# A change to a kernel

A Trainium2 kernel in raw Bass. Each change is traced through the code before it is run; then its result is given, and at the end why.

## The inputs

From the reference program:

~~~python
kernel_name = 'mk_decoder_postln_d4_seqx_r8_f991a1'
~~~

The reference program's inputs, by name, type and shape:

~~~text
x: float32 [4, 512, 128]
ctx_1024: float32 [4, 154, 128]
mask_BxSxS2_fk1: float32 [4, 512, 154]
L0_attn_Wq: float32 [128, 128]
L0_attn_bq: float32 [128]
L0_attn_Wk: float32 [128, 128]
L0_attn_bk: float32 [128]
L0_attn_Wv: float32 [128, 128]
L0_attn_bv: float32 [128]
L0_attn_dist_emb: float32 [255, 8]
L0_attn_Wo: float32 [128, 128]
L0_attn_bo: float32 [128]
L0_attn_ln_gamma: float32 [128]
L0_attn_ln_beta: float32 [128]
L0_xattn_w_q: float32 [16, 128, 64]
L0_xattn_w_k: float32 [16, 128, 64]
L0_xattn_w_v: float32 [16, 128, 64]
L0_xattn_w_o: float32 [16, 64, 128]
L0_ffn_w1: float32 [512, 128]
L0_ffn_conv_w: float32 [512, 1, 3]
L0_ffn_conv_b: float32 [512]
L0_ffn_w2: float32 [128, 512]
L1_attn_W_Q: float32 [512, 128]
L1_attn_W_K: float32 [512, 128]
L1_attn_W_V: float32 [512, 128]
L1_attn_W_g_w: float32 [512, 128]
L1_attn_W_g_b: float32 [512]
L1_attn_W_O: float32 [128, 512]
L1_attn_decay_log: float32 [8]
L1_xattn_Wq: float32 [128, 128]
L1_xattn_bq: float32 [128]
L1_xattn_Wk: float32 [128, 128]
L1_xattn_bk: float32 [128]
L1_xattn_Wv: float32 [128, 128]
L1_xattn_bv: float32 [128]
L1_ffn_router_w: float32 [8, 128]
L1_ffn_experts_bias: float32 [8]
L1_ffn_w1: float32 [8, 128, 256]
L1_ffn_w3: float32 [8, 128, 256]
L1_ffn_w2: float32 [8, 256, 128]
L1_ffn_sw1: float32 [1, 128, 256]
L1_ffn_sw3: float32 [1, 128, 256]
L1_ffn_sw2: float32 [1, 256, 128]
L2_attn_W_qkv: float32 [128, 384]
L2_attn_b_qkv: float32 [384]
L2_attn_W_out: float32 [128, 128]
L2_attn_b_out: float32 [128]
L2_xattn_Wq_c: float32 [128, 128]
L2_xattn_bq_c: float32 [128]
L2_xattn_Wk_s: float32 [128, 128]
L2_xattn_bk_s: float32 [128]
L2_xattn_Wv_s: float32 [128, 128]
L2_xattn_bv_s: float32 [128]
L2_xattn_Wq_s: float32 [128, 128]
L2_xattn_bq_s: float32 [128]
L2_xattn_Wk_c: float32 [128, 128]
L2_xattn_bk_c: float32 [128]
L2_xattn_Wv_c: float32 [128, 128]
L2_xattn_bv_c: float32 [128]
L2_xattn_Wg: float32 [128, 256]
L2_xattn_bg: float32 [128]
L2_ffn_Wg: float32 [128, 8]
L2_ffn_W1: float32 [8, 128, 256]
L2_ffn_W2: float32 [8, 256, 128]
L3_attn_Wqkv: float32 [128, 384]
L3_attn_Wo: float32 [128, 128]
L3_ffn_wg: float32 [32, 128]
L3_ffn_w1: float32 [32, 128, 128]
L3_ffn_w2: float32 [32, 128, 128]
L3_ffn_w3: float32 [32, 128, 128]
L3_ffn_sw1: float32 [128, 128]
L3_ffn_sw2: float32 [128, 128]
L3_ffn_sw3: float32 [128, 128]
~~~

## The kernel

This version passes the check below. Parts that the changes do not touch are left out, as marked.

~~~python
from contextlib import ExitStack, contextmanager
import concourse.bass as bass
from concourse import mybir
F32 = mybir.dt.float32
BF16 = mybir.dt.bfloat16
I32 = mybir.dt.int32
ALU = mybir.AluOpType
ACT = mybir.ActivationFunctionType
AX = mybir.AxisListType
P = 128
BATCH = 4
SEQ = 512
DIM = 128
TILES = BATCH * SEQ // P
TPB = SEQ // P
# ... lines 16 to 36 left out
def add_and_norm(nc, k, name):
    with layer(nc) as sem, nc.Block() as block:
# ... lines 39 to 76 left out
        def _(pe):
            for b in range(BATCH):
                pe.wait_ge(x_ready, b + 1)
                for t in range(TPB):
                    mm = nc.tensor.transpose(k.ps[:, b, t * P:(t + 1) * P], k.x[:, b * TPB + t, :], k.ident[:])
                mm.then_inc(x_turned, 1)
        @block.scalar
        def _(act):
            for b in range(BATCH):
                act.wait_ge(x_turned, b + 1)
                nc.scalar.copy(k.xT[:, b * SEQ:(b + 1) * SEQ], k.ps[:, b, :])
SCRATCH = 42000
def first_max(nc, step, out, values, desc, top, tmp):
    n, e = values.shape[1], values.shape[2]
    wide = top.unsqueeze(2).to_broadcast([P, n, e])
    step(nc.vector.tensor_reduce(top, values, AX.X, ALU.max))
    step(nc.vector.tensor_tensor(tmp, values, wide, ALU.is_equal))
    step(nc.vector.tensor_tensor(tmp, tmp, desc.unsqueeze(1).to_broadcast([P, n, e]), ALU.mult))
    step(nc.vector.tensor_reduce(top, tmp, AX.X, ALU.max))
    step(nc.vector.tensor_tensor(out, tmp, wide, ALU.is_equal))
def experts(nc, k, name, n, weights, gated_unit, func, scratch):
    cols = 384 if gated_unit else 256
    with layer(nc) as sem, nc.Block() as block:
# ... lines 100 to 112 left out
        def _(sp):
            def load(e, s, again=True):
                if again:
                    sp.wait_ge(y_summed, 4 * e - 2)
                sp.dma_start(w[:, s:s + 1, :], weights[bass.ds(e, 1), :, :].rearrange("e p c -> p e c")).then_inc(slot_loaded[s], 16)
# ... lines 118 to 171 left out
        def _(dve):
# ... lines 173 to 177 left out
            def add(u, e, c):
                dve.wait_ge(y_summed, u + 3)
                for t in range(TPB):
                    row = c * TPB + t
                    ins = nc.vector.scalar_tensor_tensor(out=k.y[:, row, :], in0=k.ps[:, 4 + c % 2, t * P:(t + 1) * P],
                                                         scalar=k.gates[:, row, bass.ds(e, 1)], in1=k.y[:, row, :],
# ... lines 184 to 196 left out
def l0_attn(nc, k):
# ... lines 198 to 205 left out
    def take(n):
        at[0] += n
        return k.scratch[:, at[0] - n:at[0]]
# ... lines 209 to 232 left out
    with layer(nc) as sem, nc.Block() as block:
# ... lines 234 to 283 left out
        def _(pe):
# ... lines 285 to 288 left out
            def spread_q(tile, hg, it, half):
                pe.wait_ge(qexp_taken, it * 2 + half + 1)
                for h in range(4):
                    mm = nc.tensor.matmul(k.ps[:, 7, h * P:(h + 1) * P], qrep[:, hg * HG + half * 4 + h, :], k.xT[:, bass.ds(tile * P, P)], start=True, stop=True)
                mm.then_inc(qexp_ready, 1)
            def spread_k(b, hg, n, bank=7):
                if bank == 7:
                    pe.wait_ge(kexp_taken, b * H + (hg * HG + n + 1))
                nc.tensor.matmul(k.ps[:, bank, :], krep[:, hg * HG + n, :], k.xT[:, bass.ds(b * SEQ, SEQ)], start=True, stop=True).then_inc(kexp_ready, 1)
            def rows_of(b, t, it, base, n):
# ... lines 299 to 302 left out
                nc.tensor.matmul(k.ps[:, n % 2, :], qhead[:, n, :, :], kT[:, bass.ds(b * SEQ, SEQ)], start=True, stop=False)
                nc.tensor.matmul(k.ps[:, n % 2, :], qexp[:, n, :, :], rel_q[:, bass.ds(t * (-P) + (511 - n * NI), SEQ)], start=False, stop=True).then_inc(a_ready, 1)
# ... lines 305 to 312 left out
            def turn(base, h):
                pe.wait_ge(probs_ready, base + h + HG + 1)
                pe.wait_ge(turned_copied, base + h - 1)
                for r in range(TPB):
                    mm = nc.tensor.transpose(k.ps[:, 4 + h % 2, r * P:(r + 1) * P], probs[:, h, r * P:(r + 1) * P], k.ident[:])
# ... lines 318 to 352 left out
            for b in range(BATCH + 1):
# ... lines 354 to 357 left out
                if b:
                    pe.wait_ge(proj_copied, b)
                    for t in range(TPB):
                        mm = nc.tensor.transpose(k.ps[:, (b - 1) % 2 * 4 + 3, t * P:(t + 1) * P], vT[:, (b - 1) % 2, t * P:(t + 1) * P], k.ident[:])
# ... lines 362 to 394 left out
            for b in range(BATCH):
                for t in range(TPB):
                    mm = nc.tensor.transpose(k.ps[:, b, t * P:(t + 1) * P], o[:, b * TPB + t, :], k.ident[:])
# ... lines 398 to 404 left out
        def _(pool):
            nc.gpsimd.memset(v9[:, :, :, 8:9], 1.0).then_inc(ones_set, 1)
            def mask_q(at, hg):
                nc.gpsimd.tensor_tensor(qhead, qT[:, bass.ds(at, P)].rearrange("p (n i) -> p n i", i=NI).unsqueeze(3).to_broadcast([P, LB, NI, HG]),
                                        k.headmask[:, hg * HG:(hg + 1) * HG].unsqueeze(1).unsqueeze(1).to_broadcast([P, LB, NI, HG]), ALU.mult).then_inc(qhead_ready, 1)
            def window(t):
                nc.gpsimd.tensor_tensor(rel_t, rel_k[:, bass.ds(t * P + NI - 1, REL)], k.ones[:, 0:1].to_broadcast([P, REL]), ALU.mult).then_inc(rel_ready, 1)
            def stage_v(tile):
                nc.gpsimd.tensor_tensor(v_b.rearrange("p t h d -> p (t h d)"), v9[:, bass.ds(tile, TPB), :, :].rearrange("p t h d -> p (t h d)"), k.ones[:, 0:1].to_broadcast([P, TPB * H * 9]), ALU.mult).then_inc(v_staged, 1)
# ... lines 414 to 441 left out
        def _(act):
# ... lines 443 to 445 left out
            def copy_rows(base, b32, n, before):
# ... lines 447 to 451 left out
                nc.scalar.copy(a_rows[:, n % 4, :], k.ps[:, n % 2, :]).then_inc(a_copied, 1)
# ... lines 453 to 468 left out
            for b in range(BATCH):
# ... lines 470 to 476 left out
                nc.scalar.copy(v9[:, b * TPB:(b + 1) * TPB, :, 0:8], k.ps[:, b % 2 * 4 + 3, :].rearrange("p (t h d) -> p t h d", t=TPB, h=H)).then_inc(v_copied, 1)
# ... lines 478 to 483 left out
            for b in range(BATCH):
                act.wait_ge(o_turned, b + 1)
                nc.scalar.copy(oT[:, b * SEQ:(b + 1) * SEQ], k.ps[:, b, :]).then_inc(oT_copied, 1)
        @block.vector
        def _(dve):
# ... lines 489 to 507 left out
            def find_max(hg, it, base):
                dve.wait_ge(b_added, base + HG + 2)
                for half in range(2):
                    part = top[:, hg, half * 4:half * 4 + 4]
                    nc.vector.tensor_reduce(part, score[:, hg, half * 4:half * 4 + 4, :], AX.X, ALU.max, negate=True).then_inc(dve_step, 1)
# ... lines 513 to 518 left out
            def divide(tile, hg, it, base):
                dve.wait_ge(heads_summed, base + HG)
                sums = k.ps[:, 6, 0:HG * 9].rearrange("p (h d) -> p h d", h=HG)
                nc.vector.reciprocal(rinv.unsqueeze(2), sums[:, :, 8:9]).then_inc(rinv_ready, 1)
                dve.wait_ge(rinv_ready, it)
                nc.vector.tensor_tensor(o[:, bass.ds(tile, 1), hg * 64:(hg + 1) * 64].rearrange("p o (h d) -> p (o h) d", h=HG), sums[:, :, 0:8], rinv.unsqueeze(2).to_broadcast([P, HG, 8]), ALU.mult).then_inc(o_ready, 1)
# ... lines 525 to 567 left out
    with layer(nc) as sem, nc.Block() as block:
# ... lines 569 to 580 left out
        def _(dve):
# ... lines 582 to 584 left out
            step(nc.vector.tensor_reduce(stat[:, 0, :], y3[:], AX.X, ALU.add))
# ... lines 586 to 588 left out
            step(nc.vector.tensor_reduce(stat[:, 1, :], sq, AX.X, ALU.add))
# ... lines 590 to 602 left out
def l0_xattn(nc, k):
# ... lines 604 to 608 left out
    def take(n):
        at[0] += n
        return k.scratch[:, at[0] - n:at[0]]
# ... lines 612 to 620 left out
    with layer(nc) as sem, nc.Block() as block:
# ... lines 622 to 674 left out
        def _(act):
            for n in range(PAIRS):
# ... lines 677 to 679 left out
                nc.scalar.copy(kT[:, n % 2, :].rearrange("p (c m) -> p c m", c=2), k.ps[:, 0:2, 0:HALF]).then_inc(kT_copied, 1)
            for g in range(4):
                act.wait_ge(vwo_ready, g + 1)
                nc.scalar.copy(vwo[:, g * 512:(g + 1) * 512].rearrange("p (n r d) -> p r n d", n=2, r=2), k.ps[:, 6:8, 0:256].rearrange("p r (n d) -> p r n d", n=2)).then_inc(vwo_copied, 1)
            for j in range(1, 4 * 2 * BATCH, 2):
                g, c = divmod(j, 2 * BATCH)
                act.wait_ge(values_ready, j + 1)
                nc.scalar.copy(values[:, c, 4 * g:4 * g + 4, :], k.ps[:MH, j % 4, :].rearrange("p (h d) -> p h d", h=4)).then_inc(values_copied[1], 1)
# ... lines 688 to 705 left out
    with layer(nc) as sem, nc.Block() as block:
# ... lines 707 to 718 left out
        y_taken = sem("l0x_y_taken")
# ... lines 720 to 726 left out
        def _(pe):
            pe.sem_inc(probs_turned, NB)
            pe.sem_inc(heads_summed, NB)
            def make_scores(b, it, base, t, u):
# ... lines 731 to 733 left out
                for h in range(U):
                    mm = nc.tensor.matmul(k.ps[:, 2 * (u % 2) + h // 2, (h % 2) * MEM:(h % 2 + 1) * MEM], xtile[:, t % 2, :], keys[:, U * u + h, bass.ds(b * MEM, MEM)], start=True, stop=True)
                mm.then_inc(scores_ready, 1)
            def turn(base, u):
# ... lines 738 to 740 left out
                for c in range(2 * U):
                    mm = nc.tensor.transpose(k.ps[:MH, 4 + c // 4, (c % 4) * P:(c % 4 + 1) * P], probs[:, g, c // 2, (c % 2) * MH:(c % 2 + 1) * MH], k.ident[:])
                mm.then_inc(probs_turned, 1)
            def sum_heads(b, it, base, t, g):
                pe.wait_ge(turned_copied, base + (g + 1))
                if g == 0:
                    pe.wait_ge(y_taken, it)
                for c in range(2 * U):
                    mm = nc.tensor.matmul(y_bank(t), probsT[:, g, c, :], values[:, bass.ds(b * 2 + c % 2, 1), U * g + c // 2, :],
# ... lines 750 to 771 left out
        def _(pool):
            pool.sem_inc(y_taken, 2)
# ... lines 774 to 779 left out
        def _(act):
            act.sem_inc(turned_copied, NB)
            def stage_x(b, t):
                nc.scalar.copy(xtile[:, t % 2, :], k.xT[:, bass.ds(b * SEQ + t * P, P)]).then_inc(x_staged, 1)
            def exp(base, u):
                act.wait_ge(max_ready, base + u + 1)
                for h in range(U):
                    ins = nc.scalar.activation(probs[:, u, h, :], probs[:, u, h, :], ACT.Exp, bias=ntop[:, u, h:h + 1], accum_out=rsum[:, u, h:h + 1])
                ins.then_inc(exp_ready, 1)
            def copy_turned(base, u):
                g = (u - 3) % NB
                act.wait_ge(probs_turned, base + (u + 2))
                act.wait_ge(heads_summed, base + (u - 2))
                nc.scalar.copy(probsT[:, g].rearrange("p (n c) l -> p n (c l)", n=2), k.ps[:MH, 4:6, :]).then_inc(turned_copied, 1)
            def take_y(it, base, t):
                act.wait_ge(heads_summed, base + NB)
                nc.scalar.copy(k.y[:, bass.ds(it - 1, 1), :], y_bank(t).unsqueeze(1)).then_inc(y_taken, 1)
            def tile(b, t, first=False):
                it = b * TPB + t
                base = it * UNITS
                for u in range(UNITS):
                    if u == 0 and t == 0:
                        stage_x(b, 0)
                    if u == 1 and t + 1 < TPB:
                        stage_x(b, t + 1)
                    if u == 3 or not first:
                        copy_turned(base, u)
                    exp(base, u)
                if not first:
                    take_y(it, base, (t - 1) % TPB)
            for t in range(TPB):
                tile(0, t, first=(t == 0))
            with act.Fori(1, BATCH) as b:
                for t in range(TPB):
                    tile(b, t)
            for u in range(3):
                copy_turned(TILES * UNITS, u)
            take_y(TILES, TILES * UNITS, TPB - 1)
        @block.vector
        def _(dve):
            nc.vector.tensor_scalar(negm, mask, -1.0, NEG, ALU.add, ALU.mult).then_inc(negm_ready, 1)
            dve.wait_ge(negm_ready, 1)
            dve.sem_inc(masked, 2)
            def find_max(it, u):
                m4 = four(probs[:, u])
                base = it * UNITS
                dve.wait_ge(scores_ready, base + u + 1)
                dve.wait_ge(probs_turned, base + u + 1)
                nc.vector.tensor_tensor(m4, scores(u), mask[:, bass.ds(it, 1), :].unsqueeze(1).to_broadcast([P, 2, 2, MEM]), ALU.mult).then_inc(masked, 1)
                dve.wait_ge(masked, base + u + 3)
                nc.vector.tensor_tensor(m4, m4, negm[:, bass.ds(it, 1), :].unsqueeze(1).to_broadcast([P, 2, 2, MEM]), ALU.add).then_inc(lowered, 1)
                dve.wait_ge(lowered, base + u + 1)
                nc.vector.tensor_reduce(ntop[:, u], probs[:, u], AX.X, ALU.max, negate=True).then_inc(max_ready, 1)
            def invert(base, u):
                dve.wait_ge(exp_ready, base + u)
                g = (u - 1) % NB
                nc.vector.reciprocal(rsum[:, g], rsum[:, g]).then_inc(rinv_ready, 1)
            find_max(0, 0)
            for u in range(1, UNITS):
                find_max(0, u)
                invert(0, u)
            with dve.Fori(1, TILES) as it:
                for u in range(UNITS):
                    find_max(it, u)
                    invert(it * UNITS, u)
            invert(TILES * UNITS, 0)
def l0_ffn(nc, k):
    F = 512
    FC = F // P
    ROUND = 1.5 * 2.0 ** 23
    at = [0]
    def take(n, dt=F32):
        at[0] += n
        s = k.scratch[:, at[0] - n:at[0]]
        return s if dt == F32 else s.bitcast(dt)
    w1 = take(F)
    taps = take(3 * F).rearrange("p (t f) -> p t f", t=3)
    convb = take(F)
    w2 = take(FC * DIM)
    w1tap = take(3 * F).rearrange("p (t f) -> p t f", t=3)
    w2q = take(FC * DIM // 2, BF16).rearrange("p (c d) -> p c d", c=FC)
    wtmp = take(F)
    wstat = take(8)
    identb = take(P // 2, BF16)
# ... lines 864 to 873 stand in the diff
        wsum_ready = sem("l0f_wsum_ready")
        wtotal_ready = sem("l0f_wtotal_ready")
        w_step = sem("l0f_w_step")
        ident_ready = sem("l0f_ident_ready")
        ends_cleared = sem("l0f_ends_cleared")
        @block.sync
        def _(sp):
            sp.dma_start(w1, k.a["l0f_w1"]).then_inc(w_loaded, 16)
            sp.dma_start(w2.rearrange("p (c d) -> p c d", c=FC), k.a["l0f_w2"]).then_inc(w_loaded, 16)
            sp.dma_start(taps, k.a["l0f_taps"].unsqueeze(0).to_broadcast([P, 3, F])).then_inc(w_loaded, 16)
            sp.dma_start(convb, k.a["L0_ffn_conv_b"].rearrange("(o e) -> o e", o=1).to_broadcast([P, F])).then_inc(w_loaded, 16)
        @block.tensor
        def _(pe):
            pe.wait_ge(wsum_ready, 1)
            nc.tensor.matmul(k.ps[:, 0, 0:2], k.ones[:], wstat[:, 0:2], start=True, stop=True).then_inc(wtotal_ready, 1)
        @block.scalar
        def _(act):
            nc.scalar.copy(identb, k.ident[:]).then_inc(ident_ready, 1)
        @block.vector
        def _(dve):
            step = Chain(dve, w_step)
            dve.wait_ge(w_loaded, 64)
            for i, w in enumerate((w1, w2)):
                step(nc.vector.tensor_reduce(wstat[:, i:i + 1], w, AX.X, ALU.add, apply_absolute_value=True))
            dve.sem_inc(wsum_ready, 1)
            dve.wait_ge(wtotal_ready, 1)
            step(nc.vector.tensor_scalar(wstat[:, 2:4], k.ps[:, 0, 0:2], 1.0 / (F * DIM), 1e-5, ALU.mult, ALU.max))
            step(nc.vector.reciprocal(wstat[:, 4:6], wstat[:, 2:4]))
            for i, w in enumerate((w1, w2)):
                step(nc.vector.tensor_scalar(wtmp, w, wstat[:, 4 + i:5 + i], None, ALU.mult))
                step(nc.vector.tensor_scalar(wtmp, wtmp, ROUND, -ROUND, ALU.add, ALU.add))
                step(nc.vector.tensor_scalar(wtmp, wtmp, 1.0, -1.0, ALU.min, ALU.max))
                if i == 0:
                    step(nc.vector.tensor_scalar(wtmp, wtmp, wstat[:, 2:3], None, ALU.mult))
                    step(nc.vector.tensor_tensor(w1tap, taps, wtmp.unsqueeze(1).to_broadcast([P, 3, F]), ALU.mult))
                else:
                    step(nc.vector.tensor_copy(w2q.rearrange("p c d -> p (c d)"), wtmp))
            nc.vector.memset(xqT[:, 0:1], 0.0)
            step(nc.vector.memset(xqT[:, SEQ + 1:SEQ + 2], 0.0))
    with layer(nc) as sem, nc.Block() as block:
        x_quantised = sem("l0f_x_quantised")
        x_turned = sem("l0f_x_turned")
        xT_copied = sem("l0f_xT_copied")
        dve_step = sem("l0f_dve_step")
        x_step = sem("l0f_x_step")
        hidden_summed = sem("l0f_hidden_summed")
        biased = sem("l0f_biased")
        silu_ready = sem("l0f_silu_ready")
        h_quantised = sem("l0f_h_quantised")
        h_turned = sem("l0f_h_turned")
        hT_copied = sem("l0f_hT_copied")
# ... lines 925 to 978 stand in the diff
                step(nc.vector.tensor_reduce(xstat[:, 0, :], xb, AX.X, ALU.max, apply_absolute_value=True))
                step(nc.vector.tensor_scalar(xstat[:, 0, :], xstat[:, 0, :], 1e-5, 1.0 / 127.0, ALU.max, ALU.mult))
                step(nc.vector.reciprocal(xstat[:, 1, :], xstat[:, 0, :]))
                step(nc.vector.tensor_tensor(xq, xb, xstat[:, 1, :].unsqueeze(2).to_broadcast([P, TPB, DIM]), ALU.mult))
                step(nc.vector.tensor_scalar(xq, xq, ROUND, -ROUND, ALU.add, ALU.add))
                step(nc.vector.tensor_scalar(xq, xq, 127.0, -128.0, ALU.min, ALU.max))
# ... lines 985 to 1011 stand in the diff
            element(BATCH - 1, quantise_next=False)
def l1_attn(nc, k):
    H, HD, W = 8, 64, 512
    PAIRS = H // 2
    EPS = 1e-6
    at = [0]
    def take(n):
        at[0] += n
        return k.scratch[:, at[0] - n:at[0]]
    wq, wk, wv, wg = (take(W) for _ in range(4))
    wo = take(PAIRS * DIM).rearrange("p (c d) -> p c d", c=PAIRS)
    gb = take(W)
    decay = take(H)
    powers = take(H * SEQ).rearrange("p (h n) -> p h n", h=H)
    start = take(SEQ)
    xb = take(SEQ)
    qT, kT = (take(PAIRS * SEQ).rearrange("p (c l) -> p c l", c=PAIRS) for _ in range(2))
    v = take(TPB * H * (HD + 1)).rearrange("p (t h d) -> p t h d", t=TPB, h=H)
    gate = take(TPB * W).rearrange("p (t f) -> p t f", t=TPB)
    tmp = take(4 * SEQ).rearrange("p (n l) -> p n l", n=4)
    scores = take(2 * TPB * SEQ).rearrange("p (n j l) -> p n j l", n=2, j=TPB)
    o = take(TPB * W).rearrange("p (t f) -> p t f", t=TPB)
    oT = take(TPB * W).rearrange("p (t f) -> p t f", t=TPB)
    rinv = take(2 * TPB).rearrange("p (n t) -> p n t", n=2)
    assert at[0] <= SCRATCH, at[0]
    with layer(nc) as sem, nc.Block() as block:
        w_loaded = sem("l1a_w_loaded")
        decay_ready = sem("l1a_decay_ready")
        p_step = sem("l1a_p_step")
        @block.sync
        def _(sp):
            sp.dma_start(wq, k.a["l1a_wq"]).then_inc(w_loaded, 16)
            sp.dma_start(wk, k.a["l1a_wk"]).then_inc(w_loaded, 16)
            sp.dma_start(wv, k.a["l1a_wv"]).then_inc(w_loaded, 16)
            sp.dma_start(wg, k.a["l1a_wg"]).then_inc(w_loaded, 16)
            sp.dma_start(wo, k.a["l1a_wo"]).then_inc(w_loaded, 16)
            sp.dma_start(gb, k.a["L1_attn_W_g_b"].rearrange("(o e) -> o e", o=1).to_broadcast([P, W])).then_inc(w_loaded, 16)
            sp.dma_start(decay, k.a["L1_attn_decay_log"].rearrange("(o e) -> o e", o=1).to_broadcast([P, H])).then_inc(w_loaded, 16)
        @block.scalar
        def _(act):
            act.wait_ge(w_loaded, 112)
            nc.scalar.activation(decay, decay, ACT.Sigmoid).then_inc(decay_ready, 1)
        @block.gpsimd
        def _(pool):
            nc.gpsimd.memset(v[:, :, :, HD:HD + 1], 1.0)
        @block.vector
        def _(dve):
            nc.vector.memset(start[:, P:SEQ], 0.0)
            nc.vector.tensor_copy(start[:, 0:P], k.ident[:]).then_inc(p_step, 1)
            dve.wait_ge(p_step, 1)
            dve.wait_ge(decay_ready, 1)
            for h in range(H):
                nc.vector.tensor_tensor_scan(powers[:, h, :], decay[:, h:h + 1].to_broadcast([P, SEQ]), start, 0.0, ALU.mult, ALU.add)
    with layer(nc) as sem, nc.Block() as block:
        x_staged = sem("l1a_x_staged")
        qk_ready = sem("l1a_qk_ready")
        exp_ready = sem("l1a_exp_ready")
        capped = sem("l1a_capped")
        qk_taken = sem("l1a_qk_taken")
        v_ready = sem("l1a_v_ready")
        v_taken = sem("l1a_v_taken")
        g_ready = sem("l1a_g_ready")
        g_biased = sem("l1a_g_biased")
        gate_ready = sem("l1a_gate_ready")
        scores_ready = sem("l1a_scores_ready")
        decayed = sem("l1a_decayed")
        heads_summed = sem("l1a_heads_summed")
        dve_step = sem("l1a_dve_step")
        head_taken = sem("l1a_head_taken")
        gated = sem("l1a_gated")
        o_turned = sem("l1a_o_turned")
        oT_copied = sem("l1a_oT_copied")
        y_summed = sem("l1a_y_summed")
        y_taken = sem("l1a_y_taken")
        @block.tensor
        def _(pe):
            with pe.Fori(0, BATCH) as b:
                pe.wait_ge(x_staged, b + 1)
                pe.wait_ge(y_taken, b + 1)
                for i, w in enumerate((wq, wk)):
# ... lines 1092 to 1120 left out
                for t in range(TPB):
                    for c in range(PAIRS):
                        mm = nc.tensor.transpose(k.ps[:, t, c * P:(c + 1) * P], o[:, t, c * P:(c + 1) * P], k.ident[:])
# ... lines 1124 to 1130 left out
        def _(act):
            act.sem_inc(y_taken, 1)
            with act.Fori(0, BATCH) as b:
                nc.scalar.copy(xb, k.xT[:, bass.ts(b, SEQ)]).then_inc(x_staged, 1)
# ... lines 1135 to 1142 left out
                for t in range(TPB):
                    act.wait_ge(o_turned, b * TPB + t + 1)
                    nc.scalar.copy(oT[:, t, :], k.ps[:, t, :]).then_inc(oT_copied, 1)
                act.wait_ge(y_summed, b + 1)
                nc.scalar.copy(k.y[:, bass.ts(b, TPB), :], k.ps[:, 6, :].rearrange("p (t d) -> p t d", t=TPB)).then_inc(y_taken, 1)
        @block.vector
        def _(dve):
            dve.sem_inc(head_taken, 2)
            with dve.Fori(0, BATCH) as b:
# ... lines 1152 to 1162 left out
                for h in range(H + 1):
# ... lines 1164 to 1169 left out
                    if h >= 1:
# ... lines 1171 to 1174 left out
                        step(nc.vector.reciprocal(rinv[:, g % 2, :], rinv[:, g % 2, :]))
# ... lines 1176 to 1179 left out
def l1_xattn(nc, k):
# ... lines 1181 to 1183 left out
    with layer(nc) as sem, nc.Block() as block:
# ... lines 1185 to 1201 left out
        def take(n):
            at[0] += n
            return k.scratch[:, at[0] - n:at[0]]
# ... lines 1205 to 1227 left out
        def _(pe):
# ... lines 1229 to 1240 left out
            def make_scores(b, it, base, half, u):
# ... lines 1242 to 1246 left out
                for n in range(2):
                    mm = nc.tensor.matmul(k.ps[:, 2 * (u % 2) + n, 0:2 * MEM], qtile[:, half, :], kspread[:, bass.ds(b, 1), U * u + 2 * n:U * u + 2 * n + 2, :], start=True, stop=True)
                mm.then_inc(scores_ready, 1)
            def turn(base, u):
# ... lines 1251 to 1253 left out
                for c in range(2 * U):
                    mm = nc.tensor.transpose(k.ps[:MH, 4 + c // 4, (c % 4) * P:(c % 4 + 1) * P], probs[:, g, c // 2, (c % 2) * MH:(c % 2 + 1) * MH], k.ident[:])
                mm.then_inc(probs_turned, 1)
            def sum_heads(b, it, base, half, g):
# ... lines 1258 to 1260 left out
                for c in range(2 * U):
                    h = U * g + c // 2
                    mm = nc.tensor.matmul(k.ps[:, 6 + half, h * 9:h * 9 + 9], probsT[:, g, c, :], v9[:, bass.ds(b, 1), c % 2, h, :], start=(c % 2 == 0), stop=(c % 2 == 1))
# ... lines 1264 to 1293 left out
        def _(act):
# ... lines 1295 to 1301 left out
            def stage_q(at, half):
                nc.scalar.mul(qtile[:, half, :], qT[:, bass.ds(at, P)], HD ** -0.5).then_inc(q_staged, 1)
# ... lines 1304 to 1318 left out
        def _(dve):
# ... lines 1320 to 1333 left out
            def find_max(base, u):
                dve.wait_ge(scores_ready, base + u + 1)
                nc.vector.tensor_reduce(ntop[:, u].rearrange("p (n h) -> p n h", n=2), scores(u), AX.X, ALU.max, negate=True).then_inc(max_ready, 1)
            def divide(it, base, half):
                dve.wait_ge(heads_summed, base + NB)
                sums = k.ps[:, 6 + half, 0:H * 9].rearrange("p (h d) -> p h d", h=H)
                nc.vector.reciprocal(rinv.unsqueeze(2), sums[:, :, 8:9]).then_inc(r_step, 1)
                dve.wait_ge(r_step, it)
                nc.vector.tensor_tensor(k.y[:, bass.ds(it - 1, 1), :].rearrange("p o (h d) -> p (o h) d", h=H), sums[:, :, 0:8], rinv.unsqueeze(2).to_broadcast([P, H, 8]), ALU.mult).then_inc(o_taken, 1)
# ... lines 1343 to 1358 left out
def l1_ffn(nc, k):
# ... lines 1360 to 1364 left out
    with layer(nc) as sem, nc.Block() as block:
# ... lines 1366 to 1390 left out
        def _(dve):
# ... lines 1392 to 1396 left out
            step(nc.vector.tensor_reduce(top1, logit, AX.X, ALU.max))
            step(nc.vector.scalar_tensor_tensor(out=logit, in0=oh1, scalar=-1e30, in1=logit, op0=ALU.mult, op1=ALU.add))
            first_max(nc, step, oh2, logit, desc, top2, tmp)
            step(nc.vector.tensor_reduce(top2, logit, AX.X, ALU.max))
# ... lines 1401 to 1403 left out
            step(nc.vector.reciprocal(w1, w1))
# ... lines 1405 to 1410 left out
    experts(nc, k, "l1f", 2 * E + 2, k.a["l1f_w"], True, ACT.Silu, k.scratch)
def l2_attn(nc, k):
# ... lines 1413 to 1416 left out
    def take(n):
        at[0] += n
        return k.scratch[:, at[0] - n:at[0]]
# ... lines 1420 to 1435 left out
    with layer(nc) as sem, nc.Block() as block:
# ... lines 1437 to 1466 left out
        def _(pe):
# ... lines 1468 to 1478 left out
            def finish(b, score_next, project_next):
# ... lines 1480 to 1483 left out
                for n in range(N):
                    mm = nc.tensor.transpose(k.ps[:, 4 + n // 4, (n % 4) * P:(n % 4 + 1) * P], attn[:, n, :], k.ident[:])
# ... lines 1486 to 1491 left out
                for n in range(N):
                    i, g = divmod(n, 4)
                    win = 4 * g + i
                    mm = nc.tensor.matmul(k.ps[:, 7, win * WIN:(win + 1) * WIN], attnT[:, n, :], vT[:, bass.ds(b * SEQ + win * (WIN // 2), WIN)], start=True, stop=True)
# ... lines 1496 to 1526 left out
        def _(act):
            act.wait_ge(w_loaded, 112)
            act.sem_inc(y_done, 1)
            def stage(b):
                for half in range(2):
                    ins = nc.scalar.copy(xw[:, half:N:2, :], k.xT[:, bass.ds(b * SEQ + half * (WIN // 2), N // 2 * WIN)].rearrange("p (n w) -> p n w", w=WIN))
# ... lines 1533 to 1536 left out
            def finish(b, score_next, project_next):
# ... lines 1538 to 1541 left out
                nc.scalar.copy(attnT.rearrange("p (i g) d -> p i (g d)", i=4), k.ps[:, 4:8, :]).then_inc(attnT_copied, 1)
# ... lines 1543 to 1545 left out
                nc.scalar.copy(o, k.ps[:, 7, :]).then_inc(o_copied, 1)
# ... lines 1547 to 1557 left out
        def _(dve):
# ... lines 1559 to 1564 left out
            def shift(b):
# ... lines 1566 to 1568 left out
                step(nc.vector.tensor_reduce(stat[:, 0, :], attn, AX.X, ALU.max))
                nc.vector.tensor_tensor(attn, attn, stat[:, 0, :].unsqueeze(2).to_broadcast([P, N, P]), ALU.subtract).then_inc(shifted, 1)
            def normalise(b):
                dve.wait_ge(exp_ready, b + 1)
                step = Chain(dve, norm_step, b * 2)
                step(nc.vector.tensor_reduce(stat[:, 1, :], attn, AX.X, ALU.add))
                step(nc.vector.reciprocal(stat[:, 1, :], stat[:, 1, :]))
                nc.vector.tensor_tensor(attn, attn, stat[:, 1, :].unsqueeze(2).to_broadcast([P, N, P]), ALU.mult).then_inc(attn_ready, 1)
            def finish(b, score_next, project_next):
# ... lines 1578 to 1589 left out
                nc.vector.tensor_tensor(k.y[:, bass.ts(b, TPB), :], k.ps[:, 6, :].rearrange("p (t d) -> p t d", t=TPB), outb.unsqueeze(1).to_broadcast([P, TPB, DIM]), ALU.add).then_inc(y_done, 1)
# ... lines 1591 to 1599 left out
def l2_xattn(nc, k):
    SCALE = DIM ** -0.5
    at = [0]
    def take(n):
        at[0] += n
        return k.scratch[:, at[0] - n:at[0]]
# ... lines 1606 to 1655 left out
    with layer(nc) as sem, nc.Block() as block:
# ... lines 1657 to 1684 left out
        def _(pe):
            with pe.Fori(0, BATCH) as b:
# ... lines 1687 to 1694 left out
                for t in range(TPB):
                    nc.tensor.matmul(k.ps[:, 3 + t // 2, (t % 2) * MEM:(t % 2 + 1) * MEM], qcT[:, t * P:(t + 1) * P], ksT[:, bass.ts(b, MEM)], start=True, stop=True)
# ... lines 1697 to 1700 left out
                for a in range(2):
                    for t in range(TPB):
                        mm = nc.tensor.transpose(k.ps[:MH, a, t * P:(t + 1) * P], p1[:, t, a * MH:(a + 1) * MH], k.ident[:])
                mm.then_inc(p1_turned, 1)
                pe.wait_ge(p2_ready, b + 1)
                for r in range(TPB):
                    for a in range(2):
                        mm = nc.tensor.transpose(k.ps[:, 3 + r // 2, (r % 2) * MEM + a * MH:(r % 2) * MEM + (a + 1) * MH], p2[:, a, r * P:(r + 1) * P], k.ident[:MH, :MH])
                mm.then_inc(p2_turned, 1)
                pe.wait_ge(p1T_copied, b + 1)
                for t in range(TPB):
                    for a in range(2):
                        nc.tensor.matmul(k.ps[:, 5, t * P:(t + 1) * P], p1T[:, a, t * P:(t + 1) * P], vs[:, bass.ds(b * 2 + a, 1), :], start=(a == 0), stop=(a == 1))
# ... lines 1714 to 1736 left out
        def _(act):
            act.sem_inc(y_done, 1)
            with act.Fori(0, BATCH) as b:
                act.wait_ge(y_done, b + 1)
                nc.scalar.copy(vsb, vs[:, bass.ts(b, 2), :])
                nc.scalar.copy(qsb.rearrange("p a m -> p (a m)"), qsT[:, bass.ts(b, MEM)])
                nc.scalar.copy(xb, k.xT[:, bass.ts(b, SEQ)]).then_inc(x_staged, 1)
# ... lines 1744 to 1751 left out
                nc.scalar.copy(p1T, k.ps[:MH, 0:2, :]).then_inc(p1T_copied, 1)
                act.wait_ge(p2_turned, b + 1)
                nc.scalar.copy(p2T.rearrange("p (n r) m -> p n (r m)", n=2), k.ps[:, 3:5, 0:2 * MEM]).then_inc(p2T_copied, 1)
                act.wait_ge(c2s_ready, b + 1)
                nc.scalar.copy(c2sT, k.ps[:, 6, :]).then_inc(c2sT_copied, 1)
                act.wait_ge(s2c_ready, b + 1)
                nc.scalar.copy(s2c, k.ps[:MH, 2, 0:2 * DIM].rearrange("p (a d) -> p a d", a=2)).then_inc(s2c_copied, 1)
                act.wait_ge(s2i_ready, b + 1)
                nc.scalar.copy(s2iT, k.ps[:, 0, :]).then_inc(s2iT_copied, 1)
# ... lines 1761 to 1763 left out
        def _(dve):
            with dve.Fori(0, BATCH) as b:
# ... lines 1766 to 1771 left out
                step(nc.vector.tensor_reduce(top1, s1, AX.X, ALU.max))
                nc.vector.tensor_tensor(p1.rearrange("p (n t) m -> p n t m", n=2), s1, top1.unsqueeze(3).to_broadcast([P, 2, 2, MEM]), ALU.subtract).then_inc(shifted, 1)
                s2 = k.ps[:MH, 5:7, :]
                step(nc.vector.tensor_reduce(stat2[:, 0, :], s2, AX.X, ALU.max))
                nc.vector.tensor_tensor(p2, s2, stat2[:, 0, :].unsqueeze(2).to_broadcast([MH, 2, SEQ]), ALU.subtract).then_inc(shifted, 1)
                dve.wait_ge(exp_ready, 2 * b + 1)
                step(nc.vector.tensor_reduce(stat1[:, 1, :], p1, AX.X, ALU.add))
                step(nc.vector.reciprocal(stat1[:, 1, :], stat1[:, 1, :]))
                nc.vector.tensor_tensor(p1, p1, stat1[:, 1, :].unsqueeze(2).to_broadcast([P, TPB, MEM]), ALU.mult).then_inc(p1_ready, 1)
                dve.wait_ge(exp_ready, 2 * b + 2)
                step(nc.vector.tensor_reduce(stat2[:, 1, :], p2, AX.X, ALU.add))
                step(nc.vector.reciprocal(stat2[:, 1, :], stat2[:, 1, :]))
# ... lines 1784 to 1792 left out
                step(nc.vector.tensor_tensor(k.y[:, bass.ts(b, TPB), :], tiles(diff), tiles(s2i), ALU.add))
                dve.sem_inc(y_done, 1)
def l2_ffn(nc, k):
# ... lines 1796 to 1805 left out
    with layer(nc) as sem, nc.Block() as block:
# ... lines 1807 to 1848 left out
        def _(dve):
# ... lines 1850 to 1853 left out
            step(nc.vector.tensor_reduce(top, logits, AX.X, ALU.max))
            nc.vector.tensor_tensor(te(tmp), logits, topw, ALU.subtract).then_inc(shifted, 1)
            dve.wait_ge(exp_ready, 1)
            step(nc.vector.tensor_reduce(top, te(prob), AX.X, ALU.add))
            step(nc.vector.reciprocal(top, top))
# ... lines 1859 to 1865 left out
            with dve.Fori(0, ROUNDS) as i:
# ... lines 1867 to 1869 left out
                step(nc.vector.tensor_reduce(here, above.rearrange("p c t e -> p c e t"), AX.X, ALU.add))
# ... lines 1871 to 1873 left out
                step(nc.vector.tensor_reduce(inc, passed.rearrange("p c e -> p e c"), AX.X, ALU.max))
# ... lines 1875 to 1881 left out
            step(nc.vector.tensor_reduce(here[:, 0, :], te(sel).rearrange("p t e -> p e t"), AX.X, ALU.add))
# ... lines 1883 to 1896 left out
            step(nc.vector.tensor_reduce(anyp, te(sel), AX.X, ALU.max))
# ... lines 1898 to 1906 left out
def l3_attn(nc, k):
    H, HD, NS = 16, 8, 4
    at = [0]
    def take(n):
        at[0] += n
        return k.scratch[:, at[0] - n:at[0]]
# ... lines 1913 to 1930 left out
    with layer(nc) as sem, nc.Block() as block:
# ... lines 1932 to 1947 left out
        def _(pe):
            pe.wait_ge(w_loaded, 48)
            for b in range(BATCH):
# ... lines 1951 to 1963 left out
                for t in range(TPB):
                    mm = nc.tensor.transpose(k.ps[:, 6 + b % 2, t * P:(t + 1) * P], vT[:, b % 2, t * P:(t + 1) * P], k.ident[:])
# ... lines 1966 to 1970 left out
        def _(act):
            act.wait_ge(ones_set, 1)
            for b in range(BATCH):
                act.wait_ge(vT_ready, b + 1)
                nc.scalar.copy(vT[:, b % 2, :], k.ps[:, 4, :]).then_inc(vT_copied, 1)
                act.wait_ge(v_ready, b + 1)
                nc.scalar.copy(v9[:, b * TPB:(b + 1) * TPB, :, 0:8], k.ps[:, 6 + b % 2, :].rearrange("p (t h d) -> p t h d", t=TPB, h=H)).then_inc(v_copied, 1)
# ... lines 1978 to 1987 left out
    with layer(nc) as sem, nc.Block() as block:
# ... lines 1989 to 2005 left out
        def _(pe):
# ... lines 2007 to 2017 left out
            def turn(u0, u, h):
                pe.wait_ge(probs_ready, u0 + (u + NS + 1))
                pe.wait_ge(copied[h % 2], u0 + (u + 1))
                for r in range(TPB):
                    mm = nc.tensor.transpose(k.ps[:, 4 + h % 2, r * P:(r + 1) * P], probs[:, h % NS, r * P:(r + 1) * P], k.ident[:])
# ... lines 2023 to 2049 left out
            for b in range(BATCH):
                for t in range(TPB):
                    mm = nc.tensor.transpose(k.ps[:, b, t * P:(t + 1) * P], o[:, b * TPB + t, :], k.ident[:])
# ... lines 2053 to 2059 left out
        def _(pool):
            def stage_q(at):
                nc.gpsimd.tensor_tensor(qtile[:, 0, :], qT[:, bass.ds(at, P)], k.ones[:], ALU.mult).then_inc(q_staged, 1)
# ... lines 2063 to 2065 left out
            def stage_k(at):
                nc.gpsimd.tensor_tensor(k_b, kT[:, bass.ds(at, SEQ)], k.ones[:, 0:1].to_broadcast([P, SEQ]), ALU.mult).then_inc(k_staged, 1)
            def spread(h):
                nc.gpsimd.tensor_tensor(kspread[:, h, :], k_b, k.headmask[:, h:h + 1].to_broadcast([P, SEQ]), ALU.mult).then_inc(k_spread, 1)
            def stage_v(at):
                nc.gpsimd.tensor_tensor(v_b.rearrange("p t h d -> p (t h d)"), v9[:, bass.ds(at, TPB), :, :].rearrange("p t h d -> p (t h d)"), k.ones[:, 0:1].to_broadcast([P, TPB * H * 9]), ALU.mult).then_inc(v_staged, 1)
# ... lines 2072 to 2104 left out
        def _(act):
# ... lines 2106 to 2111 left out
            def copy_turned(it, u, h):
                act.wait_ge(probs_turned, it * H + (u + NS + 1))
                act.wait_ge(heads_summed, it * H + (u + 1))
                nc.scalar.copy(probsT[:, h % NS, :], k.ps[:, 4 + h % 2, :]).then_inc(copied[1], 2)
# ... lines 2116 to 2126 left out
            for b in range(BATCH):
                act.wait_ge(o_turned, b + 1)
                nc.scalar.copy(oT[:, b * SEQ:(b + 1) * SEQ], k.ps[:, b, :]).then_inc(oT_copied, 1)
        @block.vector
        def _(dve):
            dve.sem_inc(copied[0], 2)
            dve.sem_inc(o_taken, 1)
            def find_max(it, h):
                dve.wait_ge(scores_ready, it * H + h + 1)
                nc.vector.tensor_reduce(nmax[:, h:h + 1], k.ps[:, h % NS, :], AX.X, ALU.max, negate=True).then_inc(max_ready, 1)
# ... lines 2137 to 2140 left out
            def divide(at, done, it, u, half):
                dve.wait_ge(heads_summed, it * H + (u + NS + 1))
                sums = k.ps[:, 6 + half, 0:HH * 9].rearrange("p (h d) -> p h d", h=HH)
                nc.vector.reciprocal(rinv[:, half, 0:HH].unsqueeze(2), sums[:, :, 8:9]).then_inc(rinv_ready, 1)
                dve.wait_ge(rinv_ready, done + 1)
                nc.vector.tensor_tensor(o[:, bass.ds(at, 1), half * 64:(half + 1) * 64].rearrange("p o (h d) -> p (o h) d", h=HH), sums[:, :, 0:8], rinv[:, half, 0:HH].unsqueeze(2).to_broadcast([P, HH, 8]), ALU.mult).then_inc(o_taken, 1)
# ... lines 2147 to 2165 left out
def l3_xattn(nc, k):
    with layer(nc) as sem, nc.Block() as block:
# ... lines 2168 to 2171 left out
        y_taken = sem("l3x_y_taken")
# ... lines 2173 to 2175 left out
        def _(pe):
            for b in range(BATCH):
# ... lines 2178 to 2184 left out
                if b:
                    pe.wait_ge(y_taken, b)
# ... lines 2187 to 2199 left out
        def _(dve):
            for b in range(BATCH):
# ... lines 2202 to 2206 left out
                nc.vector.tensor_copy(k.y[:, b * TPB:(b + 1) * TPB, :], k.ps[:, 2, :].rearrange("p (t d) -> p t d", t=TPB)).then_inc(y_taken, 1)
def l3_ffn(nc, k):
# ... lines 2209 to 2215 left out
    with layer(nc) as sem, nc.Block() as block:
# ... lines 2217 to 2245 left out
        def _(dve):
# ... lines 2247 to 2250 left out
            step(nc.vector.tensor_reduce(top, logits, AX.X, ALU.max))
            nc.vector.tensor_tensor(by_expert(tmp), logits, topw, ALU.subtract).then_inc(shifted, 1)
            dve.wait_ge(exp_ready, 1)
            step(nc.vector.tensor_reduce(top, by_expert(score), AX.X, ALU.add))
            step(nc.vector.reciprocal(top, top))
            step(nc.vector.tensor_tensor(by_expert(score), by_expert(score), topw, ALU.mult))
            g3 = group.rearrange("p (t g) -> p t g", g=G)
            step(nc.vector.tensor_reduce(group, score.rearrange("p (tg m) -> p tg m", m=E // G), AX.X, ALU.max))
# ... lines 2259 to 2275 left out
            step(nc.vector.tensor_reduce(top, by_expert(score), AX.X, ALU.add))
            step(nc.vector.tensor_scalar(top, top, 1e-9, None, ALU.add))
            step(nc.vector.reciprocal(top, top))
# ... lines 2279 to 2287 left out
    experts(nc, k, "l3f", E + 1, k.a["l3f_w"], True, ACT.Silu, k.scratch)
def decoder(nc, a, out, first=0, last=12):
    ctx = ExitStack()
    with ctx:
# ... lines 2292 to 2296 left out
        k.ctx = ctx.enter_context(nc.sbuf_tensor("ctx_rows", [P, BATCH, 2, DIM], F32))
        k.ctxT = ctx.enter_context(nc.sbuf_tensor("ctx_turned", [P, BATCH * MEM], F32))
        k.ident = ctx.enter_context(nc.sbuf_tensor("ident", [P, P], F32))
# ... lines 2300 to 2304 left out
        k.before = ctx.enter_context(nc.sbuf_tensor("before", [P, P], F32))
# ... lines 2306 to 2308 left out
        k.ps = ctx.enter_context(nc.psum_tensor("banks", [P, 8, 512], F32))
# ... lines 2310 to 2332 left out
def prologue(nc, k, ctx):
    a = k.a
    with layer(nc) as sem, nc.Block() as block:
# ... lines 2336 to 2345 left out
        def _(pool):
# ... lines 2347 to 2352 left out
            nc.gpsimd.affine_select(out=k.ident[:], in_=k.ones[:], compare_op=ALU.is_equal, fill=0.0, base=0,
                                    pattern=[[-1, P]], channel_multiplier=1).then_inc(ident_ready, 1)
        @block.tensor
        def _(pe):
            pe.wait_ge(ident_ready, 1)
            pe.wait_ge(loaded, 48)
            for b in range(BATCH):
                for t in range(TPB):
                    mm = nc.tensor.transpose(k.ps[:, b, t * P:(t + 1) * P], k.x[:, b * TPB + t, :], k.ident[:])
                mm.then_inc(turned, 1)
            for b in range(BATCH):
                for h in range(2):
                    mm = nc.tensor.transpose(k.ps[:, 4 + b // 2, (b % 2) * MEM + h * MH:(b % 2) * MEM + (h + 1) * MH], k.ctx[:MH, b, h, :], k.ident[:MH, :MH])
# ... lines 2366 to 2372 left out
        def _(act):
            act.wait_ge(turned, BATCH + 1)
            for h in range(2):
                nc.scalar.copy(k.ctxT[:, h * 2 * MEM:(h + 1) * 2 * MEM], k.ps[:, 4 + h, 0:2 * MEM])
# ... lines 2377 to 2460 left out
~~~

## The check

Each version is built for the chip and then run in the instruction-level simulator with its race detector on. The run must end, and the outputs must be finite and agree with the reference within bounds. A version can fail by a data race, a semaphore race, a deadlock, NaN or inf, wrong values, a read of memory that it has not written, or a refusal by the build. The simulator fills memory that was never written with NaN and refuses most reads of bytes that still belong to an earlier tile. The race detector takes semaphore waits and drains, with what follows from them, as order. Queue order serves between TensorE's matmuls and transposes, except in the row-tile case below; on another engine it does not order a compute instruction's write after an earlier compute instruction's read, whatever the distance. It also counts as data races, when nothing orders them, two engines on one PSUM bank and 32-partition quadrant, reads included; two matmuls from different row tiles of one tiling mode into one bank and quadrant; and two Pool instructions in which different Q7 cores both read or both write the same 16 partitions, the cores being counted from each operand's start partition. A wait on an engine's compute instruction covers its earlier compute instructions. Most reads of SBUF or PSUM bytes last written under another tensor's name are refused, padding included.

## Change 1, to the kernel above

~~~diff
--- before.py
+++ after.py
@@ -864,10 +864,10 @@
     xq = take(TPB * DIM).rearrange("p (t d) -> p t d", t=TPB)
     xqT = take(SEQ + 2)
     xstat = take(3 * TPB).rearrange("p (n t) -> p n t", n=3)
-    h = take(2 * F).rearrange("p (n f) -> p n f", n=2)
-    hq = take(F, BF16).rearrange("p (n f) -> p n f", n=2)
-    hqT = take(F, BF16).rearrange("p (n f) -> p n f", n=2)
-    hstat = take(2 * 3).rearrange("p (n t) -> p n t", n=2)
+    h = take(TPB * F).rearrange("p (n f) -> p n f", n=TPB)
+    hq = take(TPB * F // 2, BF16).rearrange("p (n f) -> p n f", n=TPB)
+    hqT = take(TPB * F // 2, BF16).rearrange("p (n f) -> p n f", n=TPB)
+    hstat = take(TPB * 2).rearrange("p (n t) -> p n t", n=TPB)
     assert at[0] <= SCRATCH
     with layer(nc) as sem, nc.Block() as block:
         w_loaded = sem("l0f_w_loaded")
@@ -925,54 +925,55 @@
         y_summed = sem("l0f_y_summed")
         y_taken = sem("l0f_y_taken")
         def psb(i):
-            return k.ps[:, 3 + i, 0:F // 2].bitcast(BF16)
+            return k.ps[:, 4 + i, 0:F // 2].bitcast(BF16)
         @block.tensor
         def _(pe):
             with pe.Fori(0, BATCH) as b:
                 pe.wait_ge(x_quantised, b + 1)
+                pe.wait_ge(y_taken, b * TPB + TPB)
                 for t in range(TPB):
-                    mm = nc.tensor.transpose(k.ps[:, 0, t * P:(t + 1) * P], xq[:, t, :], k.ident[:])
+                    mm = nc.tensor.transpose(k.ps[:, 6 + t // 2, 2 * P + t % 2 * P:3 * P + t % 2 * P], xq[:, t, :], k.ident[:])
                 mm.then_inc(x_turned, 1)
                 pe.wait_ge(xT_copied, b + 1)
-                for t in range(TPB + 2):
+                for t in range(TPB + 3):
                     if t < TPB:
                         pe.wait_ge(biased, b * TPB + t + 1)
                         for tap in range(3):
-                            mm = nc.tensor.matmul(k.ps[:, 1 + t % 2, :], xqT[:, t * P + tap:t * P + tap + P], w1tap[:, tap, :], start=(tap == 0), stop=(tap == 2))
+                            mm = nc.tensor.matmul(k.ps[:, t, :], xqT[:, t * P + tap:t * P + tap + P], w1tap[:, tap, :], start=(tap == 0), stop=(tap == 2))
                         mm.then_inc(hidden_summed, 1)
-                    if 1 <= t <= TPB:
-                        g = t - 1
+                    if 2 <= t < TPB + 2:
+                        g = t - 2
                         pe.wait_ge(h_quantised, b * TPB + g + 1)
                         pe.wait_ge(hT_copied, b * TPB + g + 1)
                         for c in range(FC):
-                            mm = nc.tensor.transpose(psb(g % 2)[:, c * P:(c + 1) * P], hq[:, g % 2, c * P:(c + 1) * P], identb)
+                            mm = nc.tensor.transpose(psb(g % 2)[:, c * P:(c + 1) * P], hq[:, g, c * P:(c + 1) * P], identb)
                         mm.then_inc(h_turned, 1)
-                    if t >= 2:
-                        g = t - 2
+                    if t >= 3:
+                        g = t - 3
                         pe.wait_ge(hT_copied, b * TPB + g + 3)
-                        pe.wait_ge(y_taken, b * TPB + g + 1)
+                        pe.wait_ge(y_taken, b * TPB + g + 3)
                         for c in range(FC):
-                            mm = nc.tensor.matmul(k.ps[:, 5 + g % 2, 0:DIM], hqT[:, g % 2, c * P:(c + 1) * P], w2q[:, c, :], start=(c == 0), stop=(c == FC - 1))
+                            mm = nc.tensor.matmul(k.ps[:, 6 + g % 2, 0:DIM], hqT[:, g, c * P:(c + 1) * P], w2q[:, c, :], start=(c == 0), stop=(c == FC - 1))
                         mm.then_inc(y_summed, 1)
         @block.scalar
         def _(act):
             act.sem_inc(hT_copied, 2)
             with act.Fori(0, BATCH) as b:
                 act.wait_ge(x_turned, b + 1)
-                nc.scalar.copy(xqT[:, 1:SEQ + 1], k.ps[:, 0, :]).then_inc(xT_copied, 1)
-                for t in range(TPB + 1):
+                nc.scalar.copy(xqT[:, 1:SEQ + 1].rearrange("p (n l) -> p n l", n=2), k.ps[:, 6:8, 2 * P:4 * P]).then_inc(xT_copied, 1)
+                for t in range(TPB + 2):
                     if t < TPB:
-                        act.wait_ge(biased, b * TPB + t + 3)
-                        nc.scalar.activation(h[:, t % 2, :], h[:, t % 2, :], ACT.Silu).then_inc(silu_ready, 1)
-                    if t >= 1:
-                        g = t - 1
+                        act.wait_ge(biased, b * TPB + t + 5)
+                        nc.scalar.activation(h[:, t, :], h[:, t, :], ACT.Silu).then_inc(silu_ready, 1)
+                    if t >= 2:
+                        g = t - 2
                         act.wait_ge(y_taken, b * TPB + g + 1)
                         act.wait_ge(h_turned, b * TPB + g + 1)
-                        nc.scalar.copy(hqT[:, g % 2, :], psb(g % 2)).then_inc(hT_copied, 1)
+                        nc.scalar.copy(hqT[:, g, :], psb(g % 2)).then_inc(hT_copied, 1)
         @block.vector
         def _(dve):
-            dve.sem_inc(biased, 2)
-            dve.sem_inc(y_taken, 2)
+            dve.sem_inc(biased, TPB)
+            dve.sem_inc(y_taken, TPB)
             def quantise_x(b):
                 step = Chain(dve, x_step, b * 6)
                 xb = k.x[:, bass.ts(b, TPB), :]
@@ -985,27 +986,27 @@
                 nc.vector.tensor_tensor(xq, xq, xstat[:, 0, :].unsqueeze(2).to_broadcast([P, TPB, DIM]), ALU.mult).then_inc(x_quantised, 1)
             def element(b, quantise_next=True):
                 step = Chain(dve, dve_step, b * (5 * TPB))
-                for t in range(TPB + 2):
+                for t in range(TPB + 3):
                     if t < TPB:
                         dve.wait_ge(hidden_summed, b * TPB + t + 1)
-                        nc.vector.tensor_tensor(h[:, t % 2, :], k.ps[:, 1 + t % 2, :], convb, ALU.add).then_inc(biased, 1)
+                        nc.vector.tensor_tensor(h[:, t, :], k.ps[:, t, :], convb, ALU.add).then_inc(biased, 1)
                     if 1 <= t <= TPB:
                         g = t - 1
-                        hg = h[:, g % 2, :]
+                        hg = h[:, g, :]
                         dve.wait_ge(silu_ready, b * TPB + g + 1)
                         dve.wait_ge(y_taken, b * TPB + g + 1)
-                        step(nc.vector.tensor_reduce(hstat[:, g % 2, 0:1], hg, AX.X, ALU.max, apply_absolute_value=True))
-                        step(nc.vector.tensor_scalar(hstat[:, g % 2, 0:1], hstat[:, g % 2, 0:1], 1e-5, 1.0 / 127.0, ALU.max, ALU.mult))
-                        step(nc.vector.reciprocal(hstat[:, g % 2, 1:2], hstat[:, g % 2, 0:1]))
-                        step(nc.vector.tensor_scalar(hg, hg, hstat[:, g % 2, 1:2], ROUND, ALU.mult, ALU.add))
+                        step(nc.vector.tensor_reduce(hstat[:, g, 0:1], hg, AX.X, ALU.max, apply_absolute_value=True))
+                        step(nc.vector.tensor_scalar(hstat[:, g, 0:1], hstat[:, g, 0:1], 1e-5, 1.0 / 127.0, ALU.max, ALU.mult))
+                        step(nc.vector.reciprocal(hstat[:, g, 1:2], hstat[:, g, 0:1]))
+                        step(nc.vector.tensor_scalar(hg, hg, hstat[:, g, 1:2], ROUND, ALU.mult, ALU.add))
                         step(nc.vector.tensor_scalar(hg, hg, -ROUND, 127.0, ALU.add, ALU.min))
-                        nc.vector.tensor_scalar(hq[:, g % 2, :], hg, -128.0, None, ALU.max).then_inc(h_quantised, 1)
-                    if t == TPB and quantise_next:
+                        nc.vector.tensor_scalar(hq[:, g, :], hg, -128.0, None, ALU.max).then_inc(h_quantised, 1)
+                    if t == TPB + 1 and quantise_next:
                         quantise_x(b + 1)
-                    if t >= 2:
-                        g = t - 2
+                    if t >= 3:
+                        g = t - 3
                         dve.wait_ge(y_summed, b * TPB + g + 1)
-                        nc.vector.tensor_scalar(k.y[:, bass.ds(b * TPB + g, 1), :], k.ps[:, 5 + g % 2, 0:DIM].unsqueeze(1), hstat[:, g % 2, 0:1], wstat[:, 3:4], ALU.mult, ALU.mult).then_inc(y_taken, 1)
+                        nc.vector.tensor_scalar(k.y[:, bass.ds(b * TPB + g, 1), :], k.ps[:, 6 + g % 2, 0:DIM].unsqueeze(1), hstat[:, g, 0:1], wstat[:, 3:4], ALU.mult, ALU.mult).then_inc(y_taken, 1)
             quantise_x(0)
             with dve.Fori(0, BATCH - 1) as b:
                 element(b)
~~~

### Trace

1. The diff, hunk by hunk.
- Hunk 1: `h`, `hq`, `hqT` go from 2 slots to `TPB` = 4. `hstat` goes from [2,3] to [4,2].
- Hunk 2, PSUM: `psb` moves from banks 3,4 to 4,5. The x transposes move from bank 0 to columns 256:512 of banks 6,7. Hidden sums move from banks 1,2 to banks 0-3. y moves from banks 5,6 to 6,7.
- Hunk 2, PE: a new `y_taken` wait of `b * TPB + TPB`. The loop becomes `TPB + 3`, with the transposes lagging 2 and y lagging 3. The y wait becomes `g + 3`.
- Hunk 2, ACT: the xT copy reads two banks, the loop becomes `TPB + 2`, and the silu wait becomes `t + 5`.
- Hunk 2, DVE: seeds of `biased` and `y_taken` go from 2 to 4.
- Hunk 3, DVE: slots by `g` and `t`, `quantise_x` at `t == TPB + 1`, y at lag 3 from banks 6,7.

2. Shapes and space. `take(TPB * F // 2, BF16)` takes 1024 fp32 words, which bitcast to 2048 bf16, so n=4 gives f=512. `hstat` is 8 words with n=4, t=2, and only indices 0:1 and 1:2 are used. The layer's whole take is about 10,600 words of 42000, so the assertion holds.

3. The x transposes. `6 + t // 2, 2 * P + t % 2 * P` gives bank 6 at 256 and 384 for t=0,1, and bank 7 at 256 and 384 for t=2,3. The copy reads `k.ps[:, 6:8, 2 * P:4 * P]`, shape [128,2,256]. Its output is `xqT[:, 1:SEQ + 1]` split as n=2, l=256. The order is t=0,1,2,3, and ScalarE may read PSUM.

4. Do x transposes meet DVE's y reads in banks 6,7? PE waits `y_taken` at `b * TPB + TPB`. For b=0 that is 4, met by the seed. For b=1 it is 8, which is the seed plus all four y reads of batch 0. For b=3 it is 16, after batch 2. No y read is outstanding. The later y matmul into bank 6 follows `pe.wait_ge(xT_copied, b + 1)`, so ACT has finished its read too. The two-bank read by ACT therefore overlaps neither PE nor DVE.

5. Hidden banks. PE waits `biased >= 4b+t+1` with seed 4. At b=0 all four pass at once on fresh banks. At b=1, t=0 it needs 5, which is DVE's read of bank 0 in batch 0. At b=1, t=3 it needs 8, the read of bank 3. Each accumulation group has its own bank, and no other group uses banks 0-3 in this block. The Trainium skill's PSUM page says a first matmul clears the bits of its whole bank, so a bank of its own keeps each sum intact.

6. Transposes into `psb`. The wait is `hT_copied >= 4b+g+1`, seed 2. For b=0, g=2 it needs 3, so copy 0 has left bank 4. For b=1, g=0 it needs 5, so copies 0,1,2 are done and tile 2 was the last in bank 4. For b=1, g=1 it needs 6, so copy 3 has left bank 5. `h_quantised >= 4b+g+1` gives the data in `hq[:, g]`.

7. y sums. `hT_copied >= 4b+g+3` minus the seed of 2 means copy 4b+g is done, so `hqT[:, g]` is filled. `y_taken >= 4b+g+3` minus the seed of 4 is 4b+g-1 reads, so tile 4b+g-2, the earlier user of that bank, has been read. At b=0, g=2 it needs 5, tile 0 taken. The start flag in bank 6 clears bits beside the old x columns, which hold nothing that still accumulates.

8. ACT reuse of `hqT`. `y_taken >= 4b+g+1` with seed 4 means y of (b-1, g) was read, so the matmul that used `hqT[:, g]` is complete. `h_turned >= 4b+g+1` gives the new bytes. Silu waits `biased >= 4b+t+5`, which is the seed plus 4b+t+1 bias adds, the exact tile.

9. DVE reuse of `h`. Can the bias add at batch b+1 overwrite `h[:, t, :]` while the last `tensor_scalar` of batch b into `hq` still reads it? Queue order alone does not serve there. DVE first waits `hidden_summed >= 4(b+1)+t+1`. PE issues that matmul after having waited `h_quantised` up to 4b+4 in batch b. The increment comes from that very `tensor_scalar`, so the read is ordered. ACT's silu access is covered by DVE's own `silu_ready` wait.

10. `hq` and `hstat`. DVE waits `y_taken >= 4b+g+1`, meaning y of (b-1, g) was taken. That instruction was the last reader of `hstat[:, g, 0:1]`. Its `y_summed` follows PE's transposes of `hq[:, g]`, so that overwrite is ordered as well. Within a batch the slots are distinct. The scalar that y reads at lag 3 was written through `step`, and five steps a tile still match `b * (5 * TPB)`.

11. `xq`. `quantise_x(b + 1)` now runs at t=5. DVE has by then waited `hidden_summed` for batch b, which PE issues after the x transposes, so `xq` has been read. That same chain passes through `x_quantised`, so the final `tensor_tensor` of the previous round is complete. For `xqT`, ACT rewrites after `x_turned` of b+1, which PE issues after the hidden matmuls of b. The edge columns are set in the preceding block.

12. Could the longer lags lock up? First batch:
- PE runs hidden 0, 1 and 2, then wants `h_quantised` 1. DVE gives it at t=1 after silu 0, which needs `biased` 5.
- PE transposes tile 0 after hidden 2, then sums hidden 3 and transposes tile 1 (quantised at DVE t=2).
- ACT does silu 2 (`biased` 7 at DVE t=2), then copies tile 0, giving `hT_copied` 3. PE's y 0 passes.
- DVE at t=3 has hidden 4, quantises tile 2, then gets `y_summed` 1.
- At t=4 ACT copies tile 2 with `y_taken` 3 under the seed; PE's y 1 needs `hT_copied` 4, ACT's t=3 copy, and `y_taken` 4.
- At t=5, PE's tile 3 transposes need `h_quantised` 4, from DVE t=4. y 2 needs `y_taken` 5, from DVE t=3.
- At t=6, y 3 needs 6, from DVE t=4, and `hT_copied` 6, ACT's last copy.
`y_taken` ends at 8, and batch 1 starts. DVE's `quantise_x(b + 1)` waits on nothing that PE holds back. The last batch omits it, and PE has no fifth trip.

13. Semaphores. Each of `biased`, `y_taken` and `hT_copied` has one incrementing engine, seeded by that engine ahead of its data increments. Every threshold counts a prefix of one ordered stream, and none is cleared in the printed lines.

14. Forecast. The riskiest new access is the sharing of banks 6 and 7 between x transposes, ACT's two-bank copy and DVE's y reads. The lines `pe.wait_ge(y_taken, b * TPB + TPB)` and `pe.wait_ge(xT_copied, b + 1)` close it. The same arithmetic in the same order leaves the values unchanged. A pass is expected.

Verdict before the run: it passes the check (chance of passing: 93 in 100).

### Result

The version passed the check.

## Why change 1 passed

A near version failed with a data race:

~~~text
PsumBankConflict: PSUM bank conflict (core 0): PE WRITE(banks) and the earlier DVE READ(banks) both use PSUM bank 6, partitions 0-31, and nothing orders them: the earlier instruction is DVE instruction #1495 and engine PE is only synchronized with DVE instructions through #1494.
[cut]
~~~

From that version to this one:

~~~diff
--- before.py
+++ after.py
@@ -931,4 +931,5 @@
             with pe.Fori(0, BATCH) as b:
                 pe.wait_ge(x_quantised, b + 1)
+                pe.wait_ge(y_taken, b * TPB + TPB)
                 for t in range(TPB):
                     mm = nc.tensor.transpose(k.ps[:, 6 + t // 2, 2 * P + t % 2 * P:3 * P + t % 2 * P], xq[:, t, :], k.ident[:])
~~~

The weakest place is banks 6 and 7. The x transposes, which the kernel before the change kept in bank 0 while y used banks 5 and 6, now share banks with y. `quantise_x(b + 1)` runs at t = 5, ahead of the DVE reads of y tiles 2 (bank 6, t = 5) and 3 (bank 7, t = 6). So `x_quantised` alone lets PE start the next batch's transposes before those reads end.

`pe.wait_ge(y_taken, b * TPB + TPB)` closes this. At b = 1 it needs 8, the seed of 4 plus all four y reads of batch 0.

The near version lacks only that line, and its message names a PE write and an earlier DVE read in bank 6, with PE synchronized "through #1494" and the read being #1495. Likely #1494 is the `tensor_tensor` that increments `x_quantised` and #1495 is the tile-2 y read that follows it; the message does not name the source lines. The clash between bank 7 and tile 3 was not run separately.

The deciding rule comes from the message and the Trainium skill's PSUM page: two engines may not use one bank and quadrant unordered, whatever the columns. The page's measured errors suggest the near version's race is real on the chip; this was not run.

The trace in hindsight. The forecast was right. Step 4 decided it: `y_taken` at 4, 8 and, for b = 3, 16 recounts correctly, and it covers exactly the pair of accesses in the near message. The other thresholds recount too: 4b+g-1 reads in step 7, the bias adds in step 8, five steps a tile in step 10. The pass settles, for the simulator, the doubts on `h` reuse (step 9) and on lock-up from the longer lags (step 12). Step 13 limits itself to the printed lines, since `layer` is left out.

To carry over. When a change moves one engine's PSUM output into banks another engine still reads, check that the writer waits on the last of those reads: a semaphore raised just before that read does not cover it, even if the columns differ.
